# A change to a kernel

A Trainium2 kernel in raw Bass. Each change is traced through the code before it is run; then its result is given, and at the end why.

## The inputs

The reference program's inputs, by name, type and shape:

~~~text
x: float32 [3125, 160]
src: int32 [100000]
dst: int32 [100000]
edge_attr_3: float32 [100000, 3]
edge_attr_4: float32 [100000, 4]
edge_attr_64: float32 [100000, 64]
edge_attr_8: float32 [100000, 8]
node_vec1: float32 [3125, 1]
L0_gnn_Wsc0: float32 [64, 64]
L0_gnn_Wsc1: float32 [32, 32]
L0_gnn_Wl1_0: float32 [64, 64]
L0_gnn_Wl1_1: float32 [32, 32]
L0_gnn_Wfc1: float32 [8, 64]
L0_gnn_Wfc2: float32 [64, 64]
L0_gnn_Wfc3: float32 [64, 192]
L0_gnn_Wl2_s: float32 [96, 64]
L0_gnn_Wl2_v: float32 [96, 32]
L0_gnn_Wa: float32 [96, 1]
L1_gnn_W_skip0: float32 [64, 96]
L1_gnn_W_skip1: float32 [32, 32]
L1_gnn_W_nl0: float32 [64, 64]
L1_gnn_W_nl1: float32 [32, 32]
L1_gnn_W_fc1: float32 [64, 64]
L1_gnn_W_fc2: float32 [64, 224]
L1_gnn_W_out_s: float32 [96, 96]
L1_gnn_W_out_v: float32 [128, 32]
~~~

## The kernel

This version passes the check below. Parts that the changes do not touch are left out, as marked.

~~~python
from contextlib import ExitStack
import concourse.bass as bass
from concourse import mybir
from concourse.alu_op_type import AluOpType as ALU
F32 = mybir.dt.float32
I32 = mybir.dt.int32
ACT = mybir.ActivationFunctionType
AX = mybir.AxisListType
N, E = 3125, 100000
FT = 5
P = 128
NT = -(-N // P)
# ... lines 13 to 15 left out
S, V = 64, 32
D = S + 3 * V
G = 4
NGRP = -(-E // (P * G))
NGRP += NGRP % 2
TILES = NGRP * G
EP = TILES * P
GE = G * P
WIN = 24
W8 = 8
SWEEP = -(-(N + 1) // W8)
ACCW = max(NP, N + WIN, SWEEP * W8 + WIN)
FEAT = 320
# ... lines 29 to 34 left out
LW = OW + 1
# ... lines 36 to 40 left out
CHUNK = (0, 32, 160)
# ... lines 42 to 49 left out
def since(eng, sem, count):
    if not isinstance(count, int) or count > 0:
        eng.wait_ge(sem, count)
def settled(eng, sem, count, passed):
    since(eng, sem, count)
    if not isinstance(count, int):
        eng.sem_inc(passed, 1)
def steps(eng, total, body, first, unroll):
    first = min(-(-first // unroll) * unroll, total)
    last = max(first, total // unroll * unroll)
    for s in range(first):
        body(s, s // unroll, s % unroll)
    if last > first:
        with eng.Fori(first // unroll, last // unroll) as j:
            for r in range(unroll):
                body(j * unroll + r, j, r)
    for s in range(last, total):
        body(s, s // unroll, s % unroll)
def idle_matmuls(pe, bank, square, count, times=4):
    for _ in range(count):
        pe.matmul(bank, square, square.unsqueeze(1).to_broadcast([P, times, P]), start=True, stop=True)
# ... lines 71 to 74 left out
def tile_at(s, lag, tiles=LOOPED):
# ... lines 76 to 81 left out
def gnn_kernel(nc, t, out):
    top = ExitStack()
    with top:
        def sb(ctx, name, shape, dt=F32):
            return ctx.enter_context(nc.sbuf_tensor(name, shape, dt))
        def pb(ctx, name, shape, dt=F32):
            return ctx.enter_context(nc.psum_tensor(name, shape, dt))
        def sem(ctx, name):
            return ctx.enter_context(nc.semaphore(name))
# ... lines 91 to 100 left out
        pos4 = sb(top, "pos4", [P, 4, WIN])
# ... lines 102 to 118 left out
        passed = sem(top, "passed")
        passed_g = sem(top, "passed_g")
        def rows(dram, tile):
            return dram[bass.ds(tile * P, P), :]
# ... lines 123 to 127 left out
        with ExitStack() as cs:
# ... lines 129 to 143 left out
            posw = sb(c1, "posw", [P, WIN])
# ... lines 145 to 148 left out
            w_v = sb(c1, "w_v", [96, 2, 96])
            w_s2 = sb(c1, "w_s2", [S, 2, S])
            w_v2 = sb(c1, "w_v2", [96, 2, 96])
            frow = skip[:, :, :].rearrange("p a f -> p (a f)")[:, 0:NT * D].rearrange("p (m a f) -> p m a f", m=NC, a=FT)
            thr = sb(c1, "thr", [P, NT - 1, 8])
            ps_n = [pb(c1p, f"ps_n{i}", [P, 512]) for i in range(6)]
            ps_e = pb(c1p, "ps_e", [P, 512])
            ps_warm = pb(c1p, "ps_warm", [P, 512])
            c1p.close()
            idx_in, tile_in, src_in, lane_ok = (sem(cs, n) for n in ("idx_in", "tile_in", "src_in", "lane_ok"))
            dirs_in, dirs_ready, sh_out = (sem(cs, n) for n in ("dirs_in", "dirs_ready", "sh_out"))
            wn_in, wn_scaled, a_in = (sem(cs, n) for n in ("wn_in", "wn_scaled", "a_in"))
            x_in = [sem(cs, f"x_in{i}") for i in range(NC)]
            f_out = sem(cs, "f_out")
            consts, ext_done, cnt_ps = (sem(cs, n) for n in ("consts", "ext_done", "cnt_ps"))
            n_ready, f_ready, res_ready = (sem(cs, n) for n in ("n_ready", "f_ready", "res_ready"))
# ... lines 165 to 175 stand in the diff
            gat = sb(c2, "gat", [P, 4, G, D])
            pos = sb(c2, "pos", [P, WIN])
            ohot = sb(c2, "ohot", [P, G, W8])
            sel = sb(c2, "sel", [P, 2, G, W8, 4])
            place = sb(c2, "place", [P, 2, 4, WIN])
            feats = sb(c2, "feats", [P, 2, G, FEAT])
            parts = sb(c2, "parts", [P, 2, FEAT])
            gparts = rel_f[:, 0:FEAT]
            zrow_w = sb(c2, "zrow_w", [ZROWS, OW])
            nst = sb(c2, "nst", [P, 8])
            seed = sb(c2, "seed", [P, 2], I32)
# ... lines 187 to 196 stand in the diff
            rz, r_in, r_ok = sem(cs, "rz"), sem(cs, "r_in"), sem(cs, "r_ok")
            z_ok, tab_out, hot_out = sem(cs, "z_ok"), sem(cs, "tab_out"), sem(cs, "hot_out")
            ea8_in = [sem(cs, f"ea8_in{i}") for i in range(2)]
            gath = [sem(cs, f"gath{i}") for i in range(4)]
            h1_ready, g1_done, h2_ready, g2_done = (sem(cs, n) for n in ("h1_ready", "g1_done", "h2_ready", "g2_done"))
            w_ready, hot_done, sel_ready = (sem(cs, n) for n in ("w_ready", "hot_done", "sel_ready"))
            prod_done, agg_done, acc_done, cur_done = (sem(cs, n) for n in ("prod_done", "agg_done", "acc_done", "cur_done"))
            part_ready, part_done, place_ready = (sem(cs, n) for n in ("part_ready", "part_done", "place_ready"))
            gpart_ready, gpart_done = sem(cs, "gpart_ready"), sem(cs, "gpart_done")
            gidx = sb(c2, "gidx", [P, 4, 4 * G], I32)
            gidx_done = sem(cs, "gidx_done")
            xt = sb(c2, "xt", [P, 2, NP + 64])
            xt_s, xt_v = xt[0:S, 0, 0:NP], xt[0:96, 1, 0:NP]
            flat = xt[:, :, :].rearrange("p a b -> p (a b)")
            dirs = flat[0:RP, 0:RT * 3 * P].rearrange("p (a c e) -> p a c e", a=RT, c=3)
            dsq, dinv, dtmp = (flat[0:RP, (3 + k) * RT * P:(4 + k) * RT * P].rearrange("p (a e) -> p a e", a=RT) for k in range(3))
            nsq, ntm, nin = (flat[:, k * TILES:(k + 1) * TILES] for k in range(3))
            fst = flat[:, 6 * RT * P:6 * RT * P + 4 * FW].rearrange("p (c f) -> p c f", c=4)
# ... lines 215 to 219 left out
            c2.close()
# ... lines 221 to 234 left out
            same = sb(c4, "same", [P, 2, G, P])
# ... lines 236 to 248 left out
            ps_x4 = pb(c4, "ps_x4", [P, G, 512])
            ps_w4 = pb(c4, "ps_w4", [P, 2, 512])
            ps_o = pb(c4, "ps_o", [P, 2, 256])
            ps_d = pb(c4, "ps_d", [P, 2, 256])
# ... lines 253 to 284 left out
            def node_bank(u):
                return ps_nd if u < NT - 1 else ps_w[0][:, 0:2, :].rearrange("p k f -> p (k f)")
            block = cs.enter_context(nc.Block())
            @block.sync
            def _(sp):
                def load_hot(g, r):
                    since(sp, hot4_done, g - 1)
                    sp.dma_start(dst_bc[:, r, :], t["hot_dst"][bass.ds(g, 1), :, :].squeeze(0)).then_inc(hot_in[r], 16)
                    sp.dma_start(dir_bc[:, r, :], t["hot_dir"][bass.ds(g, 1), :, :].squeeze(0)).then_inc(hot_in[r], 16)
                def load_edges(g, r):
                    sp.dma_start(ea64[:, r, :], t["ea64"][bass.ds(g, 1), :, :].squeeze(0)).then_inc(ea_in[r], 16)
                def load_src(g, r):
                    since(sp, same_done, g - 1)
                    sp.dma_start(src_bc[:, r, :, :].rearrange("p k e -> p (k e)"),
                                 t["src_rows"][bass.ds(g, 1), :].to_broadcast([P, GE])).then_inc(sb_in[r], 16)
                sp.dma_start(w_s[:, :, :], t["w0_s"]).then_inc(wn_in, 16)
                sp.dma_start(w_v[:, :, :], t["w0_v"]).then_inc(wn_in, 16)
                for m in range(NC):
                    here = slice(m * FT * P, (m + 1) * FT * P)
                    sp.dma_start(xt_v[:, here], t["xt"][S:D, here]).then_inc(x_in[m], 16)
                sp.dma_start(dst_i, t["dst_col"]).then_inc(idx_in, 16)
                sp.dma_start(base_i[:, :], t["dst_first"][0:1, :].to_broadcast([P, NGRP])).then_inc(idx_in, 16)
                sp.dma_start(tile_i[:, :], t["tile_first"][0:1, :].to_broadcast([P, TILES])).then_inc(tile_in, 16)
                for k in range(G):
                    sp.dma_start(slot_i[32 * k:32 * k + 32, :],
                                 t["slot_first"][k:k + 1, :].to_broadcast([32, NGRP])).then_inc(tile_in, 16)
                sp.dma_start(src_i[:, :], t["src_col"]).then_inc(src_in, 16)
                sp.wait_ge(n_ready, LOADS_AT)
                ea3_rows = t["ea3_rows"].rearrange("(a p) c e -> p a c e", p=RP)
# ... lines 314 to 326 stand in the diff
                        sp.dma_start(dirs[:, a, :, :], ea3_rows[:, a, :, :]).then_inc(dirs_in, 16)
                    sp.dma_start(sh[:, :, :], t["ea3"]).then_inc(attr_in, 16)
                    sp.wait_ge(ext_done, 1)
                    sp.dma_start(wn_s, t["w1_s"]).then_inc(wn_in2, 16)
                    sp.dma_start(wn_v, t["w1_v"]).then_inc(wn_in2, 16)
                def store_feat(u):
                    sp.wait_ge(stage_done, u + 1)
                    sp.dma_start(t["feat"][u * P:u * P + P, :], fst.rearrange("p c f -> p (c f)")).then_inc(feat_out, 16)
                wos, wov = t["L1_gnn_W_out_s"], t["L1_gnn_W_out_v"]
                def load_fc1(h):
                    q = slice(S * h, S * h + S)
                    sp.dma_start(wf1[q, q], t["L1_gnn_W_fc1"]).then_inc(w_in4, 16)
                def load_fc2(i):
                    c, at, lo, n = WF2_PARTS[i]
                    for h in range(2):
                        sp.dma_start(wf2[S * h:S * h + S, c, at:at + n], t["L1_gnn_W_fc2"][:, lo:lo + n]).then_inc(w_in4, 16)
# ... lines 343 to 357 left out
                def spread_dirs(j):
                    sp.dma_start(t["hot_dir"][bass.ds(j * 2, 2), :, :].rearrange("g (k n c) e -> (g k) n (c e)", k=G, c=4),
                                 t["sh_rows"][bass.ds(j * 2 * G, 2 * G), :, :].rearrange("k c e -> k (c e)").unsqueeze(1)
                                 .to_broadcast([2 * G, W8, 4 * P])).then_inc(hot_out, 16)
                def load(u, j, r):
# ... lines 363 to 368 left out
                    if r == 0:
                        for tab in t["tabs"]:
                            sp.dma_start(tab[bass.ds(j * ZROWS, ZROWS), :], zrow_w[:, :]).then_inc(tab_out, 16)
                        two = bass.ds(j * 2, 2)
# ... lines 373 to 397 left out
                for c in range(3):
                    q = slice(V * c, V * c + V)
# ... lines 400 to 412 left out
                def first_rows(g):
                    _, rows = nc.values_load_multi_w_load_instructions(
                        tile_i[0:1, bass.ds(g * G, G)], engines=[mybir.EngineType.SP], min_val=0, max_val=N)
                    return rows
                first_0 = first_rows(0)
                def load_window(g, r):
                    if not isinstance(g, int) or g > 0:
                        settled(sp, x_ready, g - 1, passed)
# ... lines 421 to 425 left out
                    for k in range(G):
                        sp.dma_start(tabw[32 * k:32 * k + 32, r, :], t["feat"][bass.ds(first[k], W8), :]
# ... lines 428 to 462 left out
            def _(pool):
                pool.memset(w1[:, :], 0.0).then_inc(w_zero, 1)
                pool.memset(w2[:, :], 0.0).then_inc(w_zero, 1)
# ... lines 466 to 470 left out
                pool.iota(posw[:, :], pattern=[[1, WIN]], base=P, channel_multiplier=0,
# ... lines 472 to 475 left out
                pool.iota(pos[:, :], pattern=[[1, WIN]], base=0, channel_multiplier=0,
# ... lines 477 to 493 left out
                def gather(u, j, r):
# ... lines 495 to 497 left out
                    if not isinstance(u, int):
                        pool.sem_inc(passed, 1)
                    for k in range(G):
                        at = r % 4 * G + k
                        pool.indirect_dma_start(
                            out=gat[:, r % 4, k, :], out_offset=None, in_=t["f0"],
                            in_offset=bass.IndirectOffsetOnAxis(ap=gidx[:, r // 4, at:at + 1], axis=0),
# ... lines 505 to 510 left out
                def scatter(u, j, r):
# ... lines 512 to 514 left out
                    settled(pool, sidx_done, u + 1, passed)
                    for k in range(2):
                        pool.indirect_dma_start(
                            out=t["tabs"][into[k]],
                            out_offset=bass.IndirectOffsetOnAxis(ap=sidx[:, r, k:k + 1], axis=0),
# ... lines 520 to 527 left out
                def root5(m):
                    chunk = slice(m * FT, (m + 1) * FT)
                    first, var, scale, tmp = ntmp[:, 0, chunk], ntmp[:, 1, chunk], rstd[:, chunk], shift[:, chunk]
# ... lines 531 to 535 left out
                    link6(pool.tensor_tensor(scale, first, tmp, ALU.mult))
                    link6(pool.tensor_tensor(tmp, mv[:, chunk, 0], scale, ALU.mult))
# ... lines 538 to 543 left out
            def _(act):
                for m in range(NC):
                    here = slice(m * FT * P, (m + 1) * FT * P)
                    act.dma_start(xt_s[:, here], t["xt"][0:S, here]).then_inc(x_in[m], 16)
                    if m == 0:
                        act.dma_start(a_col[:, :], t["a_col"]).then_inc(a_in, 16)
                    act.dma_start(xres[:, m * FT:(m + 1) * FT, :], t["x_rows"][:, m * FT:(m + 1) * FT, :]).then_inc(x_in[m], 16)
                act.wait_ge(wn_in, 16 * 2)
                act.activation(w_s2[:, :, :], w_s[:, :, :], ACT.Copy, scale=1.0 / 8.0).then_inc(wn_scaled, 1)
                act.activation(w_v2[:, :, :], w_v[:, :, :], ACT.Copy, scale=float(V) ** -0.5).then_inc(wn_scaled, 1)
                act.wait_ge(a_in, 16)
                for u in range(NT):
                    m, at = divmod(u, FT)
                    act.wait_ge(n_ready, u + 1)
                    act.activation(frow[:, m, at, :], ps_n[u % 6][:, 0:D], ACT.Copy,
                                   scale=a_col[:, u:u + 1]).then_inc(f_ready, 1)
                    if at == FT - 1:
                        act.wait_ge(f_ready, u + 1)
                        act.dma_start(tile_rows(t["f0"], m),
                                      frow[:, m, :, :]).then_inc(f_out, 16)
# ... lines 564 to 570 stand in the diff
                    inv = 3072.0 ** -0.5
                    act.activation(r_s[0:S, 0, :], r_raw[0:S, 0, 0:65], ACT.Copy, scale=inv).then_inc(r_ok, 1)
                    act.activation(r_s[96:P, 1, :], r_raw[96:P, 1, 0:65], ACT.Copy, scale=inv * 3.0 ** -0.5).then_inc(r_ok, 1)
                    for c in range(3):
                        act.activation(r_v[S:P, 1 + c, V * c:V * c + V], r_raw[S:P, 3, 0:V], ACT.Copy, scale=inv).then_inc(r_ok, 1)
                    act.activation(r_v[0:96, 0, :], r_raw[0:96, 2, :], ACT.Copy, scale=inv).then_inc(r_ok, 1)
                def scale_outputs():
                    act.wait_ge(w_in4, 16 * (8 + 2 * len(WF2_PARTS)))
                    inv = 1.0 / 32.0
                    act.activation(ro_s[0:V, :], ro_raw[0:V, 0, :], ACT.Copy, scale=inv * 3.0 ** -0.5).then_inc(ro_ok, 1)
                    act.activation(ro_s[V:S, :], ro_raw[V:S, 0, :], ACT.Copy, scale=inv).then_inc(ro_ok, 1)
                    act.activation(ro_s[S:P, :], ro_raw[S:P, 0, :], ACT.Copy, scale=inv).then_inc(ro_ok, 1)
                    for k in range(2):
                        for q in range(4):
                            cross = q == 3 or (k == 1 and q == 1)
                            act.activation(ro_v[V * q:V * q + V, k, :], ro_raw[V * q:V * q + V, 1 + k, :], ACT.Copy,
                                           scale=inv * (2.0 ** -0.5 if cross else 1.0)).then_inc(ro_ok, 1)
# ... lines 588 to 600 left out
                    act.activation(fst[:, 0, V:96], bank[:, 0:S], ACT.Copy)
                    act.activation(fst[:, 0, 96:FW].rearrange("p (c u) -> p c u", c=3)[:, :, 0:V], v, ACT.Copy)
                    act.activation(fst[:, 1:4, 0:V], v, ACT.Copy)
                def crosses(u, bank):
                    for k in range(3):
                        plus, minus = P + S * ((k + 1) % 3), P + S * ((k + 2) % 3)
                        v_plus, v_minus = 160 + V * ((k + 2) % 3), 160 + V * ((k + 1) % 3)
                        act.activation(fst[:, 1 + k, plus:plus + V], bank[:, v_plus:v_plus + V], ACT.Copy)
                        last = act.activation(fst[:, 1 + k, minus:minus + V], bank[:, v_minus:v_minus + V], ACT.Copy, scale=-1.0)
                    last.then_inc(stage_done, 1)
                    act.wait_ge(stage_done, u + 1)
                    act.sem_inc(y_done, 1)
                def collect(u, r):
                    act.wait_ge(part_ready, u + 1)
                    since(act, agg_done, u - 1)
                    act.activation(parts[:, r % 2, :], ps_p[:, 0:FEAT], ACT.Copy).then_inc(part_done, 1)
# ... lines 617 to 631 stand in the diff
                                       ACT.Copy).then_inc(gidx_done, 1)
                    if u == ROWS_ROOT:
                        act.wait_ge(dsq_done, 1)
                        act.activation(dtmp, dsq, ACT.Sqrt).then_inc(droot_done, 1)
                    if u == SH_ROOT:
                        act.wait_ge(sq_done, 1)
                        act.activation(ntm, nsq, ACT.Sqrt).then_inc(root_done, 1)
                    if u == W8:
                        scale_updates()
                    if u == RO_SCALE:
                        scale_outputs()
                    v = tile_at(u, 3)
                    if v is not None:
                        turned(v, ps_nd)
                    v = tile_at(u, 4)
                    if v is not None:
                        skipped(v, ps_nd)
                        rows_out(v, ps_nd)
                    v = tile_at(u, 5)
                    if v is not None:
                        crosses(v, ps_nd)
# ... lines 653 to 696 left out
                def normalise(m):
                    act.wait_ge(shift_done, m + 1)
                    for u in range(m * FT, (m + 1) * FT):
                        act.activation(orow[:, u, :], orow[:, u, :], ACT.Identity, scale=rstd[:, u:u + 1],
# ... lines 701 to 707 left out
            def tile_sums(pe, r, ready):
                for k in range(G):
                    last = pe.matmul(ps_p[32 * k:32 * k + 32, 0:FEAT], sel[:, r, k, :, :].rearrange("p w c -> p (w c)"),
                                     feats[:, r, k, :], start=True, stop=True)
                last.then_inc(ready, 1)
            def window_sums(pe, part, at, r, ready):
                v0, v1 = 2 * S, 2 * S + 96
                for c in range(3):
                    pe.matmul(ps_g[r][V * c:V * c + V, 72:96], part[:, v0 + V * c:v0 + V * c + V], at[:, 0, :],
                              start=True, stop=True)
                for c in range(3):
                    pe.matmul(ps_g[r][96:P, 72:96], part[:, v1 + V * c:v1 + V * c + V], at[:, 1 + c, :],
                              start=c == 0, stop=c == 2)
                for h in range(2):
                    last = pe.matmul(ps_g[r][S * h:S * h + S, 0:72], part[:, S * h:S * h + S],
                                     at[:, h:h + 3, :].rearrange("p c w -> p (c w)"), start=True, stop=True)
                last.then_inc(ready, 1)
            @block.tensor
            def _(pe):
                pe.wait_ge(consts, 1)
                idle_matmuls(pe, ps_warm[:, :], ones[:, :], 5)
                pe.wait_ge(wn_scaled, 2)
                for u in range(NT):
                    if u % FT == 0:
                        pe.wait_ge(x_in[u // FT], 48)
                    since(pe, f_ready, u - 5)
                    since(pe, res_ready, u - 5)
                    parts_n = ps_n[u % 6][:, 0:2 * D].rearrange("p (k f) -> p k f", k=2)
                    here = slice(u * P, u * P + P)
                    pe.matmul(parts_n[:, :, 0:S], xt_s[:, here], w_s2[:, :, :], start=True, stop=True)
                    pe.matmul(parts_n[:, :, S:D], xt_v[:, here], w_v2[:, :, :], start=True, stop=True).then_inc(n_ready, 1)
                pe.wait_ge(ext_done, 1)
                pe.wait_ge(consts, 3)
# ... lines 741 to 762 stand in the diff
                    pe.wait_ge(acc_done, groups)
                    pe.wait_ge(r_ok, 6)
                    if bank is ps_nd:
                        since(pe, y_done, u)
                    here = slice(u * P, u * P + P)
                    to_s, to_v = bank[:, 0:65], bank[:, 65:161]
                    pe.matmul(to_s, acc_a[:, 0, here], r_s[:, 0, :], start=True, stop=False)
                    pe.matmul(to_s, acc_b[:, 0, here], r_s[:, 1, :], start=False, stop=True)
                    pe.matmul(to_v, acc_b[:, 0, here], r_v[:, 0, :], start=True, stop=False)
                    for c in range(3):
                        last = pe.matmul(to_v, acc_a[:, c, here], r_v[:, 1 + c, :], start=False, stop=c == 2)
                    last.then_inc(r_ready, 1)
                def turn(u, bank, done):
                    pe.wait_ge(x1_done, u + 1)
                    pe.transpose(bank[0:S, 0:P], xres[:, u, 0:S], ident[:, :])
                    pe.transpose(bank[0:96, P:2 * P], xres[:, u, S:D], ident[:, :]).then_inc(done, 1)
                def project(u, bank, turned, done):
                    pe.wait_ge(wn_in2, 32)
                    pe.wait_ge(turned, u + 1)
                    pe.matmul(bank[:, 0:160], xt2_s, wn_s, start=True, stop=True)
                    pe.matmul(bank[:, 160:352], xt2_v, wn_v, start=True, stop=True).then_inc(done, 1)
                def fast():
                    def step(s, j, r):
                        if runs(s, NGRP):
                            layer1(s, r, j)
                        u, _, ur = lagged(s, j, r, 3, 2)
                        if runs(u, NGRP):
                            since(pe, part_done, u)
                            pe.wait_ge(sel_ready, u + 1)
                            pe.wait_ge(prod_done, u + 1)
                            tile_sums(pe, ur, part_ready)
                        if runs(s, NGRP):
                            layer2(s, r)
                        v, _, vr = lagged(s, j, r, 1, 2)
                        if runs(v, NGRP):
                            layer3(v, vr)
                        if runs(u, NGRP):
                            pe.wait_ge(part_done, u + 1)
                            pe.wait_ge(place_ready, u + 1)
                            since(pe, acc_done, u)
                            window_sums(pe, parts[:, ur, :], place[:, ur, :, :], ur, agg_done)
                        v = tile_at(s, 0)
                        if v is not None:
                            update(v, ps_nd, groups_before(v))
                        v = tile_at(s, 3)
                        if v is not None:
                            turn(v, ps_nd, tr_done)
                        v = tile_at(s, 4)
                        if v is not None:
                            project(v, ps_nd, xt2_done, y_ready)
# ... lines 813 to 818 left out
                def general():
                    pe.matmul(ps_nd[:, :], ident[:, :], ident[:, :].unsqueeze(1).to_broadcast([P, 4, P]),
# ... lines 821 to 826 left out
                    def step(u, j, r):
# ... lines 828 to 832 left out
                        settled(pe, prod_done, u + 1, passed)
                        with pe.Fori(0, SWEEP) as n:
                            pe.wait_ge(sel_ready, u * SWEEP + n + 1)
                            tile_sums(pe, r, gpart_ready)
                            settled(pe, gpart_done, u * SWEEP + n + 1, passed)
                            pe.wait_ge(place_ready, 1)
                            window_sums(pe, gparts, place[:, 0, :, :], r, agg_done)
                            settled(pe, acc_done, u * SWEEP + n + 1, passed)
# ... lines 841 to 845 left out
                def node_pass():
                    pe.wait_ge(y_done, NT)
                    for u in range(NT):
                        since(pe, gy_done, u)
                        update(u, ps_nd, 1)
                        turn(u, ps_nd, gtr_done)
                        project(u, ps_nd, gxt_done, gy_ready)
# ... lines 853 to 857 left out
                def second_layer(gather):
# ... lines 859 to 867 left out
                    def step(s, j, r):
# ... lines 869 to 871 left out
                        if runs(s, NPAIR):
                            pe.wait_ge(relu_done, j * 2 + r // 2 + 1)
                            since(pe, feat_done, s)
                            at = slice(P * (r % 2), P * (r % 2) + P)
                            for c in range(3):
                                for h in range(2):
                                    rows_h = slice(S * h, S * h + S)
                                    last = pe.matmul(ps_w4[:, h, P * c:P * c + P], wf2[rows_h, c, :],
                                                     hid[rows_h, r // 2, at], start=True, stop=True)
                            last.then_inc(w4_ready, 1)
# ... lines 882 to 884 left out
                        if runs(u, NPAIR):
                            pe.wait_ge(feat_done, u + 1)
                            since(pe, ov_done, u)
                            for k in range(2):
                                pe.matmul(ps_o[:, k, 0:96], prod[0:96, ur % 2, k, 0, :], ro_s[0:96, :], start=True, stop=True)
                                for c in range(2):
                                    last = pe.matmul(ps_o[:, k, 96 + 64 * c:192 + 64 * c], prod[:, ur % 2, k, 1 + c, :],
                                                     ro_v[:, c, :], start=True, stop=True)
                            last.then_inc(o_ready, 1)
                        u, uj, ur = lagged(s, j, r, 2, 4)
                        if runs(u, NPAIR):
# ... lines 896 to 898 left out
                            for k in range(2):
                                last = pe.matmul(ps_d[:, k, 0:LW], same[:, ur // 2, ur % 2 * 2 + k, :],
                                                 msg[:, ur % 2, k, :], start=True, stop=True)
                            last.then_inc(d_ready, 1)
                    front(0, 0, 0)
                    split_steps(pe, NPAIR, 2, step, 4, short=2)
                def window_gather(g, r, turn):
                    pe.wait_ge(tabw_in[r], 16 * G * (turn + 1))
                    pe.wait_ge(hot4_done, g + 1)
                    for c in range(3):
                        for k in range(G):
                            rows_k = slice(32 * k, 32 * k + 32)
                            last = pe.matmul(ps_x4[:, k, P * c:P * c + P], tabw[rows_k, r, CHUNK[c]:CHUNK[c] + P], hot[rows_k, r, :], start=True, stop=True)
                    last.then_inc(x_ready, 1)
                def sweep_gather(g, r, turn):
                    for k in range(G):
                        q = g * G + k
                        if k == 0:
                            settled(pe, tabw_in[r], 16 * G * (turn + 1), passed)
                        with pe.Fori(0, NT) as b:
                            settled(pe, goh_done, q * NT + b + 1, passed_g)
                            pe.transpose(ps_x4[:, 2, 3 * P:4 * P], goh[:, :], ident[:, :]).then_inc(gt_ready, 1)
                            settled(pe, goht_done, q * NT + b + 1, passed_g)
                            pe.matmul(ps_x4[:, 3, 0:D], goht[:, :], f1[:, bass.ds(b, 1), 0:D].squeeze(1),
                                      start=True, stop=True).then_inc(gx_ready, 1)
                        settled(pe, gfeat_done, q + 1, passed)
                        for c in range(3):
                            last = pe.transpose(ps_x4[:, k, P * c:P * c + P], gfeat[:, c, :], ident[:, :])
                    last.then_inc(x_ready, 1)
                def join(bank, count):
                    pe.drain().then_inc(joined, 1)
                    idle_matmuls(pe, bank[:, :], ident[:, :], count)
                    pe.wait_ge(joined, 5)
                pe.wait_ge(win_set, 1)
                ok = pe.value_load(win_ok[0:1, 0:1], min_val=0, max_val=1)
                with pe.If(ok):
                    fast()
                    pe.wait_ge(w_in4, 16 * (8 + 2 * len(WF2_PARTS)))
                    join(ps_p, 1)
                    hidden(0, 0, 0)
                    second_layer(window_gather)
                with pe.Else():
                    general()
                    node_pass()
                    pe.wait_ge(w_in4, 16 * (8 + 2 * len(WF2_PARTS)))
                    join(ps_p, 1)
                    hidden(0, 0, 0)
                    second_layer(sweep_gather)
                def addend(m, part, start, stop):
                    for h in range(2):
                        last = pe.matmul(ps_so[m % 4][h], ident[:, :], part[:, :, 96 * h:96 * h + 96], start=start, stop=stop)
                    return last
                def skips(m):
                    addend(m, skip[:, m * FT:(m + 1) * FT, :], True, False)
                pe.wait_ge(relu_done, NGRP)
                skips(0)
                skips(1)
                pe.wait_ge(feat_done, NPAIR)
                skips(2)
                pe.wait_ge(ov_done, NPAIR)
                pe.wait_ge(sum_done, NPAIR)
                skips(3)
                for m in range(NC):
                    if m == 3:
                        pe.wait_ge(sg_done, 1)
# ... lines 964 to 971 left out
            def _(dve):
# ... lines 973 to 977 left out
                def lanes():
# ... lines 979 to 982 left out
                    first(dve.tensor_tensor(pos4[:, :, :], posw[:, :].unsqueeze(1).to_broadcast([P, 4, WIN]),
                                            mask4[:, :].unsqueeze(2).to_broadcast([P, 4, WIN]), ALU.mult))
# ... lines 985 to 1004 left out
                def judge():
                    first(dve.tensor_scalar(ext[:, 0:1], ext[:, 0:1], float(WIN), None, ALU.is_ge))
# ... lines 1007 to 1011 left out
                    first(dve.tensor_scalar(ext[:, 7:8], base_f[:, 0:1], float(LOOPED[-1] * P + P - WIN - W8), None, ALU.is_gt))
# ... lines 1013 to 1127 left out
                def select(u, r, rel, count):
# ... lines 1129 to 1132 left out
                    dve.tensor_tensor(sel[:, r, :, :, :], ohot[:, :, :].unsqueeze(3).to_broadcast([P, G, W8, 4]),
                                      y[:, bass.ds(u * G, G), :].unsqueeze(2).to_broadcast([P, G, W8, 4]),
# ... lines 1135 to 1137 left out
                def products(u, j, r):
# ... lines 1139 to 1141 left out
                    dve.tensor_tensor(feats[:, h, :, 0:2 * S].rearrange("p k (a s) -> p k a s", a=2),
                                      ps_w[h][:, :, 0:2 * S].rearrange("p k (a s) -> p k a s", a=2),
                                      gat[:, r, :, 0:S].unsqueeze(2).to_broadcast([P, G, 2, S]), ALU.mult)
                    gv = gat[:, r, :, S:D].rearrange("p k (c u) -> p k c u", c=3)
                    for to, at in ((2 * S, 2 * S), (2 * S + 96, 2 * S + V)):
                        last = dve.tensor_tensor(feats[:, h, :, to:to + 96].rearrange("p k (c u) -> p k c u", c=3),
                                                 ps_w[h][:, :, at:at + V].unsqueeze(2).to_broadcast([P, G, 3, V]),
                                                 gv, ALU.mult)
                    last.then_inc(prod_done, 1)
                def add_window(r, base):
                    for acc, at, n in ((acc_a, 0, 3), (acc_b, 72, 1)):
                        part = acc[:, :, bass.ds(base, WIN)]
                        last = dve.tensor_tensor(part, part,
                                                 ps_g[r][:, at:at + n * WIN].rearrange("p (c w) -> p c w", c=n), ALU.add)
                    last.then_inc(acc_done, 1)
                def fast():
                    def step(s, j, r):
                        if runs(s, NGRP):
                            since(dve, part_ready, s - 1)
                            select(s, r % 2, pad_off[:, bass.ds(s * G, G)], s + 1)
                            products(s, j, r)
                        u, _, ur = lagged(s, j, r, 2, 4)
                        if runs(u, NGRP):
                            base = dve.value_load(base_i[0:1, bass.ds(u, 1)], min_val=0, max_val=N)
                            dve.wait_ge(agg_done, u + 1)
                            since(dve, acc_done, u)
                            add_window(ur % 2, base)
                        if runs(s, NGRP):
                            positions(r % 2, slot_rel[:, bass.ds(s, 1)])
# ... lines 1171 to 1201 left out
                        if v is not None:
                            updated(v, ps_nd)
# ... lines 1204 to 1211 left out
                def general():
                    positions(0, lane_f[:, 0:1])
                    def step(u, j, r):
# ... lines 1215 to 1218 left out
                        since(dve, acc_done, u * SWEEP)
# ... lines 1220 to 1234 left out
                        settled(dve, cur_done, u * (SWEEP + 1), passed)
                        dve.tensor_copy(dcur[:, :], dst_f[:, bass.ds(u * G, G)]).then_inc(cur_done, 1)
                        with dve.Fori(0, SWEEP) as n:
                            dve.wait_ge(cur_done, u * (SWEEP + 1) + n + 1)
                            select(u, r % 2, dcur[:, :], u * SWEEP + n + 1)
                            settled(dve, gpart_ready, u * SWEEP + n + 1, passed)
                            dve.tensor_copy(gparts, ps_p[:, 0:FEAT]).then_inc(gpart_done, 1)
# ... lines 1242 to 1246 left out
                def node_pass():
                    chained[0] = 0
                    dve.wait_ge(y_done, NT)
                    for u in range(NT):
                        updated(u, ps_nd)
                        normalised(u)
                        dve.wait_ge(gtr_done, u + 1)
                        dve.tensor_copy(xt2_s, ps_nd[0:S, 0:P])
                        dve.tensor_copy(xt2_v, ps_nd[0:96, P:2 * P]).then_inc(gxt_done, 1)
                        dve.wait_ge(gy_ready, u + 1)
                        dve.tensor_copy(f1[:, u, 0:S], ps_nd[:, 0:S])
                        dve.tensor_copy(f1[:, u, S:D], ps_nd[:, 160:256])
                        dve.tensor_copy(skip[:, u, :].rearrange("p (k f) -> p k f", k=2),
                                        ps_nd[:, S:S + 384].rearrange("p (k f) -> p k f", k=2)[:, :, 0:96]).then_inc(gy_done, 1)
                def second_layer(sweep):
                    def window_hot(g, r, turn):
                        dve.wait_ge(hot_in[r], 32 * (turn + 1))
                        since(dve, x_ready, g - 1)
                        dve.scalar_tensor_tensor(hot[:, r, :], dst_bc[:, r, :], slot_f[:, bass.ds(g, 1)], dir_bc[:, r, :],
                                                 ALU.is_equal, ALU.mult).then_inc(hot4_done, 1)
                    def equal(g, r, turn):
                        dve.wait_ge(sb_in[r], 16 * (turn + 1))
                        since(dve, d_ready, 2 * (g - 1))
                        dve.tensor_tensor(same[:, r, :, :], src_bc[:, r, :, :],
                                          src_f[:, bass.ds(g * G, G)].unsqueeze(2).to_broadcast([P, G, P]),
# ... lines 1272 to 1279 left out
                    def finish(u, r):
                        dve.wait_ge(os_done, u + 1)
                        dve.tensor_tensor(ash[:, :, :, :], ps_o[:, :, 96:128].unsqueeze(2).to_broadcast([P, 2, 3, V]),
                                          sh[:, bass.ds(u * 2, 2), :].unsqueeze(3).to_broadcast([P, 2, 3, V]),
# ... lines 1284 to 1287 left out
                    def target(u, r):
                        two = bass.ds(u * 2, 2)
# ... lines 1290 to 1323 left out
                def sweep(g):
                    for k in range(G):
                        q = g * G + k
                        settled(dve, gfeat_done, q, passed)
                        dve.memset(gacc[:, :], 0.0)
                        dve.tensor_copy(gsh[:, :], sh[:, bass.ds(q, 1), :].squeeze(1))
                        dve.tensor_copy(gcur[:, :], dst_f[:, bass.ds(q, 1)]).then_inc(gcur_done, 1)
                        with dve.Fori(0, NT) as b:
                            settled(dve, gcur_done, q * (NT + 1) + b + 1, passed_g)
                            dve.tensor_scalar(goh[:, :], lane[:, :], gcur[:, 0:1], None, ALU.is_equal).then_inc(goh_done, 1)
                            settled(dve, gt_ready, q * NT + b + 1, passed_g)
                            dve.tensor_copy(goht[:, :], ps_x4[:, 2, 3 * P:4 * P]).then_inc(goht_done, 1)
                            settled(dve, gx_ready, q * NT + b + 1, passed_g)
                            dve.tensor_tensor(gacc[:, :], gacc[:, :], ps_x4[:, 3, 0:D], ALU.add)
                            dve.tensor_scalar(gcur[:, :], gcur[:, :], float(-P), None, ALU.add).then_inc(gcur_done, 1)
                        settled(dve, gcur_done, (q + 1) * (NT + 1), passed)
# ... lines 1340 to 1349 left out
                        settled(dve, gstep, q * 2 + 1, passed)
# ... lines 1351 to 1354 left out
                        settled(dve, gstep, q * 2 + 2, passed)
                        dve.scalar_tensor_tensor(gfeat[:, 0, 0:V], v[2], y[2], gacc[:, 0:V],
                                                 ALU.mult, ALU.add).then_inc(gfeat_done, 1)
                def join():
                    dve.drain().then_inc(joined, 1)
                    dve.wait_ge(joined, 5)
                ok = dve.value_load(win_ok[0:1, 0:1], min_val=0, max_val=1)
                with dve.If(ok):
                    fast()
                    join()
                    second_layer(None)
                with dve.Else():
                    general()
                    node_pass()
                    join()
# ... lines 1370 to 1375 left out
                def update5(m):
                    r, so = m % 2, ps_so[m % 4]
                    chunk = slice(m * FT, (m + 1) * FT)
# ... lines 1379 to 1403 left out
def split_steps(eng, units, lag, body, unroll=2, short=0, head=0):
    first = -(-max(lag + 2, head) // unroll) * unroll
    last = max(first, (units - short) // unroll * unroll)
    for s in range(first):
        body(s, s // unroll, s % unroll)
    if last > first:
        with eng.Fori(first // unroll, last // unroll) as j:
            for r in range(unroll):
                body(j * unroll + r, j, r)
    for s in range(last, units + lag):
        body(s, s // unroll, s % unroll)
def kernel(**inputs):
    import numpy as np
# ... lines 1417 to 1419 left out
    arr = {k: np.asarray(v) for k, v in inputs.items()}
    def pad(a, n, value):
        full = np.full((n,) + a.shape[1:], value, a.dtype)
        full[:a.shape[0]] = a
        return full
    def cols(a):
        return np.ascontiguousarray(a.reshape(-1, P, *a.shape[1:]).swapaxes(0, 1))
    x = pad(arr["x"], NP, 0)
    by_part = np.concatenate([x[:, :S], x[:, S:].reshape(NP, V, 3).transpose(0, 2, 1).reshape(NP, 3 * V)], 1)
    src, dst = pad(arr["src"], EP, N), pad(arr["dst"], EP, N)
    ea8, ea64 = pad(arr["edge_attr_8"], EP, 0), pad(arr["edge_attr_64"], EP, 0)
    data = {
        "x_rows": cols(x), "xt": np.ascontiguousarray(by_part.T),
        "a_col": cols(pad(arr["node_vec1"][:, 0], NP, 0)),
        "src_col": cols(src), "dst_col": cols(dst), "src_rows": src.reshape(NGRP, GE),
        "dst_rows": dst.reshape(NGRP, G, P), "tile_first": np.ascontiguousarray(dst[::P]).reshape(1, TILES),
        "slot_first": np.ascontiguousarray(dst[::P].reshape(NGRP, G).T),
# ... lines 1437 to 1445 stand in the diff
    data["w0_s"] = np.stack([arr["L0_gnn_Wl1_0"], arr["L0_gnn_Wsc0"]], 1)
    data["w0_v"] = np.zeros((3 * V, 2, 3 * V), np.float32)
    for c in range(3):
        data["w0_v"][V * c:V * c + V, 0, V * c:V * c + V] = arr["L0_gnn_Wl1_1"]
        data["w0_v"][V * c:V * c + V, 1, c::3] = arr["L0_gnn_Wsc1"]
    data["w1_s"] = np.concatenate([arr["L1_gnn_W_nl0"], arr["L1_gnn_W_skip0"]], 1)
    data["w1_v"] = np.zeros((3 * V, 2, 3 * V), np.float32)
    for k, name in enumerate(("L1_gnn_W_nl1", "L1_gnn_W_skip1")):
        for c in range(3):
            data["w1_v"][c::3, k, V * c:V * c + V] = arr[name]
    data["w1_v"] = data["w1_v"].reshape(3 * V, 6 * V)
    arrays, t = {}, {}
    for name, a in data.items():
        arrays["in_" + name] = np.ascontiguousarray(a)
        t[name] = nc.dram_tensor("in_" + name, a.shape, mybir.dt.from_np(a.dtype), kind="ExternalInput").ap()
    def scratch(name, shape):
# ... lines 1462 to 1472 left out
~~~

## The check

Each version is built for the chip and then run in the instruction-level simulator with its race detector on. The run must end, and the outputs must be finite and agree with the reference within bounds. A version can fail by a data race, a semaphore race, a deadlock, NaN or inf, wrong values, a read of memory that it has not written, or a refusal by the build. The simulator fills memory that was never written with NaN and refuses most reads of bytes that still belong to an earlier tile.

## Change 1, to the kernel above

~~~diff
--- before.py
+++ after.py
@@ -165,11 +165,11 @@
             zeroed, dv, rdv, win_set, src_set = (sem(cs, n) for n in ("zeroed", "dv", "rdv", "win_set", "src_set"))
             dsq_done, droot_done = sem(cs, "dsq_done"), sem(cs, "droot_done")
             c2 = ExitStack()
-            w1 = sb(c2, "w1", [16, P])
+            w1 = sb(c2, "w1", [48, P])
             w2 = sb(c2, "w2", [P, P])
             w3 = sb(c2, "w3", [P, 192])
             w3raw = ro_raw[:, 0:2, :].rearrange("p a b -> p (a b)")
-            ea8 = sb(c2, "ea8", [16, 2, 256])
+            ea8 = sb(c2, "ea8", [48, 2, P])
             y = f1[:, :, :].rearrange("p a b -> p (a b)")[:, 0:4 * TILES].rearrange("p (a c) -> p a c", c=4)
             h1 = sb(c2, "h1", [P, 2, 256])
             h2 = sb(c2, "h2", [P, 2, 256])
@@ -187,10 +187,11 @@
             pidx = sb(c2, "pidx", [P, 1])
             dcur = sb(c2, "dcur", [P, G])
             ps_h = pb(c2, "ps_h", [P, 512])
-            ps_h1, ps_h2 = ps_h[:, 0:256], ps_h[:, 256:512]
             ps_nd = pb(c2, "ps_nd", [P, 512])
             ps_w = [pb(c2, f"ps_w{i}", [P, G, 256]) for i in range(2)]
             ps_p = pb(c2, "ps_p", [P, 512])
+            ps_h1 = [ps_h[:, 0:P], ps_nd[:, 352:352 + P]]
+            ps_h2 = [ps_h[:, 256:256 + P], ps_p[:, FEAT:FEAT + P]]
             ps_gw = pb(c2, "ps_g", [P, 2, 256])
             ps_g = [ps_gw[:, i, :] for i in range(2)]
             w_in, w_zero, w3_ok, y_in = sem(cs, "w_in"), sem(cs, "w_zero"), sem(cs, "w3_ok"), sem(cs, "y_in")
@@ -314,13 +315,15 @@
                 sh_rows = t["sh_rows"].rearrange("(a p) c e -> p a c e", p=RP)
                 sp.wait_ge(w_zero, 2)
                 for h in range(2):
-                    sp.dma_start(w1[8 * h:8 * h + 8, S * h:S * h + S], t["L0_gnn_Wfc1"]).then_inc(w_in, 16)
-                    sp.dma_start(w2[S * h:S * h + S, S * h:S * h + S], t["L0_gnn_Wfc2"]).then_inc(w_in, 16)
+                    for q in range(2):
+                        sp.dma_start(w1[32 * q + 8 * h:32 * q + 8 * h + 8, S * h:S * h + S], t["L0_gnn_Wfc1"]).then_inc(w_in, 16)
+                    for q in range(2):
+                        sp.dma_start(w2[S * h:S * h + S, S * q:S * q + S], t["L0_gnn_Wfc2"]).then_inc(w_in, 16)
                     sp.dma_start(w3raw[S * h:S * h + S, :], t["L0_gnn_Wfc3"]).then_inc(w_in, 16)
                 sp.dma_start(y[:, :, :], t["ea4"]).then_inc(y_in, 16)
                 def load_ea8(u, r):
                     since(sp, h1_ready, u - 1)
-                    sp.dma_start(ea8[:, r, :], t["ea8"][:, bass.ds(u * 256, 256)]).then_inc(ea8_in[r], 16)
+                    sp.dma_start(ea8[:, r, :], t["ea8"][:, bass.ds(u * P, P)]).then_inc(ea8_in[r], 16)
                 def load_rows():
                     sp.wait_ge(n_ready, NT)
                     for a in range(RT):
@@ -564,7 +567,7 @@
                 act.wait_ge(src_in, 16)
                 act.activation(gidx[:, 0, :], src_i[:, 0:4 * G], ACT.Copy).then_inc(gidx_done, 1)
                 act.activation(src_f[:, :], src_i[:, :], ACT.Copy).then_inc(src_set, 1)
-                act.wait_ge(w_in, 16 * 6)
+                act.wait_ge(w_in, 16 * 10)
                 act.activation(w3[:, :], w3raw[:, :], ACT.Copy, scale=1.0 / 8.0).then_inc(w3_ok, 1)
                 def scale_updates():
                     act.wait_ge(r_in, 16 * 8)
@@ -617,15 +620,17 @@
                 def gelus(u, j, r):
                     act.wait_ge(h1_ready, u + 1)
                     since(act, h2_ready, u - 1)
-                    act.activation(h1[:, r % 2, :], ps_h1[:, :], ACT.Gelu_apprx_tanh,
-                                   scale=8.0 ** -0.5).then_inc(g1_done, 1)
+                    for q in range(2):
+                        last = act.activation(h1[:, r % 2, P * q:P * q + P], ps_h1[q], ACT.Gelu_apprx_tanh, scale=8.0 ** -0.5)
+                    last.then_inc(g1_done, 1)
                     v, _, vr = lagged(u, j, r, 3, 16)
                     if runs(v, NGRP):
                         collect(v, vr)
                     act.wait_ge(h2_ready, u + 1)
                     since(act, w_ready, u - 1)
-                    act.activation(h2[:, r % 2, :], ps_h2[:, :], ACT.Gelu_apprx_tanh,
-                                   scale=1.0 / 8.0).then_inc(g2_done, 1)
+                    for h in range(2):
+                        last = act.activation(h2[:, r % 2, P * h:P * h + P], ps_h2[h], ACT.Gelu_apprx_tanh, scale=1.0 / 8.0)
+                    last.then_inc(g2_done, 1)
                     if r % 4 == 0 and runs(u + 4, NGRP):
                         since(act, prod_done, u - 8)
                         act.activation(gidx[:, (r // 4 + 1) % 4, :], src_i[:, bass.ds(u * G + 4 * G, 4 * G)],
@@ -741,22 +746,30 @@
                 pe.matmul(ps_e[:, 0:1], ones[:, :], ext[:, 2:3], start=True, stop=True).then_inc(cnt_ps, 1)
                 pe.wait_ge(f_ready, NT)
                 pe.wait_ge(res_ready, NT)
-                pe.wait_ge(w_in, 16 * 6)
+                pe.wait_ge(w_in, 16 * 10)
                 pe.wait_ge(w3_ok, 1)
                 def layer1(u, r, j):
                     pe.wait_ge(ea8_in[r], 16 * (j + 1))
                     since(pe, g2_done, u)
-                    pe.matmul(ps_h1[:, :], w1[:, :], ea8[:, r, :], start=True, stop=True).then_inc(h1_ready, 1)
+                    for q in range(2):
+                        at = slice(32 * q, 32 * q + 16)
+                        last = pe.matmul(ps_h1[q], w1[at, :], ea8[at, r, :], start=True, stop=True)
+                    last.then_inc(h1_ready, 1)
                 def layer2(u, r):
                     pe.wait_ge(g1_done, u + 1)
                     since(pe, g2_done, u)
-                    pe.matmul(ps_h2[:, :], w2[:, :], h1[:, r, :], start=True, stop=True).then_inc(h2_ready, 1)
+                    for c in range(2):
+                        for h in range(2):
+                            rows_h, cols_c = slice(S * h, S * h + S), slice(S * c, S * c + S)
+                            last = pe.matmul(ps_h2[h][cols_c, :], w2[rows_h, cols_c], h1[rows_h, r, P * c:P * c + P],
+                                             start=True, stop=True)
+                    last.then_inc(h2_ready, 1)
                 def layer3(u, r):
                     pe.wait_ge(g2_done, u + 1)
                     since(pe, prod_done, u - 1)
-                    for k in range(G):
-                        h = S * (k // 2)
-                        last = pe.matmul(ps_w[r][:, k, 0:192], h2[h:h + S, r, P * (k % 2):P * (k % 2) + P],
+                    for k in (0, 3, 2, 1):
+                        h = S * (k % 2)
+                        last = pe.matmul(ps_w[r][:, k, 0:192], h2[h:h + S, r, P * (k // 2):P * (k // 2) + P],
                                          w3[h:h + S, :], start=True, stop=True)
                     last.then_inc(w_ready, 1)
                 def update(u, bank, groups):
@@ -1437,9 +1450,11 @@
         "ea3_rows": np.ascontiguousarray(pad(arr["edge_attr_3"], EP, 1).reshape(TILES, P, 3).transpose(0, 2, 1)),
         "dst_first": np.ascontiguousarray(dst[::GE]).reshape(1, NGRP),
         "ea3": cols(pad(arr["edge_attr_3"], EP, 1)), "ea4": cols(pad(arr["edge_attr_4"], EP, 0)),
-        "ea8": np.ascontiguousarray(ea8.reshape(NGRP, 2, 256, 8).transpose(1, 3, 0, 2)).reshape(16, NGRP * 256),
+        "ea8": np.zeros((48, NGRP * P), np.float32),
         "ea64": np.ascontiguousarray(ea64.reshape(NGRP, 2, 2, P, 64).transpose(0, 2, 4, 1, 3)).reshape(NGRP, P, 256),
     }
+    halves = ea8.reshape(NGRP, 2, 2, P, 8).transpose(2, 1, 4, 0, 3).reshape(2, 16, NGRP * P)
+    data["ea8"][0:16], data["ea8"][32:48] = halves[0], halves[1]
     for name in arr:
         if name.startswith(("L0_gnn_W", "L1_gnn_W")):
             data[name] = arr[name]
~~~

### Trace

**1. The hunks in order.**
- `w1` grows from 16 to 48 partitions. `ea8` goes from `[16, 2, 256]` to `[48, 2, P]`, so its bytes per partition halve from 2048 to 1024.
- `ps_h1` becomes two views: `ps_h[:, 0:128]` and `ps_nd[:, 352:480]`. `ps_h2` becomes `ps_h[:, 256:384]` and `ps_p[:, 320:448]`.
- SP loads `w1` at rows 32q+8h and `w2` as four 64×64 blocks. `load_ea8` moves 128 columns per group.
- ACT and PE wait for `w_in` 160 instead of 96.
- `gelus` issues two activations per layer, with the increment on the second.
- `layer1` makes two matmuls, `layer2` makes four, and `layer3` takes k in the order 0, 3, 2, 1 with new slices.
- The host builds `ea8` as 48 rows, with halves at 0:16 and 32:48.

**2. Semaphore counts.** Each h issues 2 `w1`, 2 `w2` and 1 `w3raw` DMAs, which is 5; two trips make 10, times 16 is 160. Both waits say `16 * 10`. `h1_ready`, `g1_done`, `h2_ready` and `g2_done` still rise once per group, on the last instruction of each set. On PE and on ACT that last instruction follows the earlier ones of its set. The counts agree.

**3. Data layout.** `ea8.reshape(NGRP, 2, 2, P, 8).transpose(2, 1, 4, 0, 3)` puts tile 2a+b in half b, rows 8a to 8a+7.
- `layer1` with q=b contracts rows 32q to 32q+15 of `w1`. These are block diagonal: `pool.memset(w1[:, :], 0.0)` zeroes all 48 rows first, and SP waits `w_zero` 2. Tile 2a+q lands in `h1` rows 64a, columns 128q.
- `layer2` reads rows 64h and columns 128c, which is tile 2h+c, and writes partitions 64c of `ps_h2[h]`. ACT copies that to `h2` columns 128h.
- `layer3` for tile k reads rows 64(k%2) and columns 128(k//2), so c=k%2 and h=k//2.

For k=1: `layer1` gives a=0, q=1; `layer2` gives h=0, c=1; `layer3` reads rows 64 to 127, columns 0 to 127. This matches, so values are right if nothing collides.

**4. Unwritten reads and legality.** The matmuls read only rows 0:16 and 32:48 of `ea8`, and the DMA fills all 48 rows. `w2` gets all four blocks. Start partitions are 0, 32 and 64, and each output is 128 fp32 columns inside one bank. Columns 480 and 448 end below 512. These operands pass.

**5. Do the new columns overlap old data by bytes?** In `ps_p`, `tile_sums` and `collect` use 0:FEAT, that is 0:320; the new view starts at 320. In `ps_nd`, `project` ends at column 352, where the new view starts. No byte overlap shows in the printed uses. `join(ps_p, 1)` writes the whole bank, but in the `fast` arm PE has by then waited for `g2_done` in the last `layer3`, and for `part_done` before the last `window_sums`.

**6. Does byte separation suffice?** The Trainium skill's PSUM page says that two engines touching one bank and quadrant at once collide even at disjoint columns: an error is raised and reads come back wrong. So each new neighbour in `ps_p` and `ps_nd` needs an order, not just its own columns. The kernel's waits have that shape: `window_sums` waits for `acc_done` at u although `ps_g[ur]` alternates halves of one bank.

**7. `ps_p`, step s=3.** PE order is `layer1(3)`, then `tile_sums` for u=0 (writes `ps_p[:, 0:320]`, `part_ready` becomes 1), then `layer2(3)`, which waits:
`pe.wait_ge(g1_done, u + 1)`, i.e. 4, and `since(pe, g2_done, u)`, i.e. 3.
It then writes `ps_p[:, 320:448]` with h=1, on partitions 0:64 and 64:128.
ACT order in `gelus(3)` is: two activations, `g1_done` becomes 4; then v=0, `collect(0)`, which waits `part_ready` 1 and reads `ps_p[:, 0:FEAT]` on all partitions; then `act.wait_ge(h2_ready, u + 1)`.
So `collect(0)` stands after the increment that releases `layer2(3)`, and before the wait on `layer2`'s completion.

**8. Is there another edge?** The read's own signal is `part_done`. PE waits on `part_done` 1 only after `layer2(3)`, in the block before `window_sums`; before `tile_sums` it waits `since(pe, part_done, u)`, which is 0 and so no wait. `g2_done` 3 is from the preceding group, ahead of the `collect`. No edge orders the TensorE write against the ScalarE read in either direction. Both become ready at about the same moment, when `g1_done` reaches 4. In the middle, at s=100, `layer2(100)` waits `g1_done` 101 and `g2_done` 100 while `collect(97)` reads; PE has waited only `part_done` 97, which is group 96. The same gap stands up to s=NGRP-1. Before the change `layer2` wrote `ps_h` only, so the gap was harmless.

**9. `ps_nd`.** `layer1(s)` waits `g2_done` s, then writes `ps_nd[:, 352:480]`. In step s-1 ACT continues after that increment into `turned`, `skipped`, `rows_out` and `crosses` on `ps_nd`. `crosses` reads `bank[:, v_plus:v_plus + V]` there. Its completion goes to `y_done`, which PE awaits only in `update`. This is a second bank collision of the same sort, on steps where `tile_at` gives a tile. The schedule of `tile_at` is left out.

**10. Row tiles.** `layer1` and `layer2` send their two row tiles to separate banks. In `layer3`, k=3 (rows 64) and k=2 (rows 0) follow each other into the second bank of `ps_w[r]`. The skill warns about different row tiles in one bank, and no semaphore separates these two. Whether they overlap depends on array timing, so this is weaker than step 7.

**11. Weighing.** Counts, layout and byte ranges hold, and every wait can still be met, so a hang is not expected. The earliest fault is step 7: at s=3 TensorE writes `ps_p` while ScalarE reads it, with nothing ordering them. The `ps_nd` case follows, and the `layer3` order is only possible. A PSUM bank conflict report is the forecast.

Verdict before the run: it fails with a data race (chance of passing: 12 in 100).

### Result

The version failed with a data race.

~~~text
PsumBankConflict: PSUM bank conflict (core 0): PE WRITE(ps_w0) and the earlier PE WRITE(ps_w0) both use PSUM bank 3, partitions 0-31, and nothing orders them: the earlier instruction is PE instruction #70 and engine PE is only synchronized with PE instructions through #64. PSUM collision: two Tensor Engine matmuls from different row tiles (stationary operands at SBUF partitions 64 and 0, tiling mode 64x128) write the same PSUM bank quadrant (partitions 0-127 and 0-127) without ordering. The PE array runs different row tiles of one tiling mode concurrently; on trn2 this is NRT error 1004 (PSUM_COLLISION) at 4 or more fp32 columns per matmul and silently wrong sums at 1-2 columns.
Prior Instruction I-5544 :  PE Matmult out=[dt.float32@ps_w0_set+768:[[1024, 128], [1, 192]]] in=[dt.float32@w3_set+12288:[[192, 64], [1, 192]], dt.float32@h2_set+32896:[[512, 64], [1, 128]]] start_tensor_calc=True stop_tensor_calc=True tile_size=(64, 128) tile_position=(64, 0) 
Current Instruction I-5545 :  PE Matmult out=[dt.float32@ps_w0_set+512:[[1024, 128], [1, 192]]] in=[dt.float32@w3_set:[[192, 64], [1, 192]], dt.float32@h2_set+128:[[512, 64], [1, 128]]] start_tensor_calc=True stop_tensor_calc=True tile_size=(64, 128) tile_position=(0, 0) 
~~~

## Trying a fix

Step 10 found it: `ps_w0+768` is k=3 from partition 64, instruction #70, and `ps_w0+512` is k=2 from partition 0, both in bank 3. Each bank needs one row tile, so the host must swap tile order. The patch also orders the sharing in steps 7 and 9.

~~~diff
--- before.py
+++ after.py
@@ -191,8 +191,8 @@
             ps_w = [pb(c2, f"ps_w{i}", [P, G, 256]) for i in range(2)]
             ps_p = pb(c2, "ps_p", [P, 512])
-            ps_h1 = [ps_h[:, 0:P], ps_nd[:, 352:352 + P]]
             ps_h2 = [ps_h[:, 256:256 + P], ps_p[:, FEAT:FEAT + P]]
             ps_gw = pb(c2, "ps_g", [P, 2, 256])
             ps_g = [ps_gw[:, i, :] for i in range(2)]
+            ps_h1 = [ps_h[:, 0:P], ps_gw[:, 0, 96:96 + P]]
             w_in, w_zero, w3_ok, y_in = sem(cs, "w_in"), sem(cs, "w_zero"), sem(cs, "w3_ok"), sem(cs, "y_in")
             rz, r_in, r_ok = sem(cs, "rz"), sem(cs, "r_in"), sem(cs, "r_ok")
@@ -768,7 +768,7 @@
                     pe.wait_ge(g2_done, u + 1)
                     since(pe, prod_done, u - 1)
-                    for k in (0, 3, 2, 1):
-                        h = S * (k % 2)
-                        last = pe.matmul(ps_w[r][:, k, 0:192], h2[h:h + S, r, P * (k // 2):P * (k // 2) + P],
+                    for k in (0, 2, 1, 3):
+                        h = S * (k // 2)
+                        last = pe.matmul(ps_w[r][:, k, 0:192], h2[h:h + S, r, P * (k % 2):P * (k % 2) + P],
                                          w3[h:h + S, :], start=True, stop=True)
                     last.then_inc(w_ready, 1)
@@ -798,5 +798,8 @@
                     def step(s, j, r):
                         if runs(s, NGRP):
+                            since(pe, acc_done, s - 3)
                             layer1(s, r, j)
+                        else:
+                            pe.wait_ge(g2_done, NGRP)
                         u, _, ur = lagged(s, j, r, 3, 2)
                         if runs(u, NGRP):
@@ -805,4 +808,6 @@
                             pe.wait_ge(prod_done, u + 1)
                             tile_sums(pe, ur, part_ready)
+                        if runs(u, NGRP):
+                            pe.wait_ge(part_done, u + 1)
                         if runs(s, NGRP):
                             layer2(s, r)
@@ -1454,5 +1459,5 @@
         "ea64": np.ascontiguousarray(ea64.reshape(NGRP, 2, 2, P, 64).transpose(0, 2, 4, 1, 3)).reshape(NGRP, P, 256),
     }
-    halves = ea8.reshape(NGRP, 2, 2, P, 8).transpose(2, 1, 4, 0, 3).reshape(2, 16, NGRP * P)
+    halves = ea8.reshape(NGRP, 2, 2, P, 8).transpose(1, 2, 4, 0, 3).reshape(2, 16, NGRP * P)
     data["ea8"][0:16], data["ea8"][32:48] = halves[0], halves[1]
     for name in arr:
~~~

Rows 0 now feed only k=0 and 1, rows 64 only k=2 and 3, one bank each, and the host order matches. `part_done` orders `collect` before `layer2`; `acc_done` orders `add_window` before `layer1` in `ps_g`; `g2_done` guards the last `tile_sums`. Every new count is reachable from earlier steps. The remaining risk is a left-out line that uses `ps_g` or `ps_p`, or a conflict that the first one hid. Chance of passing: 80 in 100.

The patched version passed the check.

The run confirms the `layer3` order with its host layout; the patched version was not run on a chip. It cures the fault. The moves and waits for steps 7 and 9 were not tested alone. They give up overlap: `layer2` waits for `collect`, and `layer1` for `add_window`. "Every new count is reachable from earlier steps" is false: `part_done` at u+1 needs `tile_sums` of the same step. "Each bank needs one row tile" is stricter than the rule: two row tiles may write one bank and quadrant when a semaphore orders them, so the swap on the host was one way to a cure and not the only one. For step 9 the patch does not order the sharing of `ps_nd`; it moves the `layer1` output to `ps_g` and orders it there.

## Why change 1 failed

The deciding rule is in the message and on the Trainium skill's PSUM page: matmuls from different row tiles of one tiling mode may not write one bank and quadrant unordered, and PE issue order does not suffice. Before the change, `h = S * (k // 2)` gave each bank of `ps_w[r]` one row tile. A chip would be harmed: the writes are 192 fp32 columns wide, and error 1004 starts at 4.

The trace in hindsight. The forecast of a bank conflict was right, but the trace put the wrong pair first: step 10 named the reported one and ranked it low.
Step 10, "this is weaker", and step 11, "only possible": the pair was reported.
Step 11, "The earliest fault is step 7: at s=3": `layer3` first runs with v=0, at s=1.
Step 4, "each output is 128 fp32 columns": that holds for `layer1` and `layer2`; `layer3` writes 192.
Step 5, "No byte overlap shows in the printed uses": `general` writes `ps_nd[:, :]`, which covers 352:480.
Step 9, "which PE awaits only in `update`": `node_pass` also has `pe.wait_ge(y_done, NT)`.
The gaps of steps 7 and 9 are likely real, but no run reported them; step 9 rests on the left-out `tile_at`. The patched version orders `collect` before `layer2` with `part_done`, and takes the `layer1` output out of `ps_nd`.

To carry over. When matmuls on part of the rows are reassigned or reordered, list for each PSUM bank the start partition of the stationary operand of every matmul that writes the bank. Two row tiles of one tiling mode in one bank and quadrant with no semaphore wait or explicit drain between them are a fault.
